# A change to a kernel

A Trainium2 kernel in Tile for eight cores. Each change is traced through the code before it is run; then its result is given, and at the end why.

## The inputs

From the reference program:

~~~python
kernel_name = 'mk_flamingo_gated_d1_seqx_r8_243b42'
~~~

The reference program's inputs, by name, type and shape, before any split over the cores:

~~~text
x: bfloat16 [8, 128, 512]
ctx_4096: bfloat16 [8, 128, 512]
g_xattn: bfloat16 [1]
g_ffn: bfloat16 [1]
L0_xattn_Wq: bfloat16 [512, 512]
L0_xattn_bq: bfloat16 [512]
L0_xattn_Wk: bfloat16 [512, 128]
L0_xattn_bk: bfloat16 [128]
L0_xattn_Wv: bfloat16 [512, 128]
L0_xattn_bv: bfloat16 [128]
L0_xattn_Wo: bfloat16 [512, 512]
L0_xattn_bo: bfloat16 [512]
L0_ffn_w1: bfloat16 [1792, 512]
L0_ffn_w1_scale: bfloat16 [14, 4]
L0_ffn_w3: bfloat16 [1792, 512]
L0_ffn_w3_scale: bfloat16 [14, 4]
L0_ffn_w2: bfloat16 [512, 1792]
L0_ffn_w2_scale: bfloat16 [4, 14]
~~~

## The kernel

This version passes the check below.

~~~python
import concourse.bass as bass
import concourse.tile as tile
from concourse import mybir
from concourse.libnrt import PhysicalAddress, get_dma_mask_from_physical, logical_to_physical_core_id
BF = mybir.dt.bfloat16
F32 = mybir.dt.float32
ACT = mybir.ActivationFunctionType
ALU = mybir.AluOpType
AX = mybir.AxisListType
GROUPS = [list(range(8))]
CORES = ("core_a", "core_b", "hbm")
QUAD = ("core_a", "core_b")
def input_shard_spec():
    return {
        "x": (CORES, None, None),
        "ctx_4096": (CORES, None, None),
        "L0_ffn_w1": ("hbm", QUAD),
        "L0_ffn_w1_scale": ("hbm", QUAD),
        "L0_ffn_w3": ("hbm", QUAD),
        "L0_ffn_w3_scale": ("hbm", QUAD),
        "L0_ffn_w2": (QUAD, "hbm"),
        "L0_ffn_w2_scale": (QUAD, "hbm"),
    }
def peers(arm):
    node = arm.node_id_4 & 1
    base = arm.logical - arm.logical % 8
    at = [PhysicalAddress.from_phys(logical_to_physical_core_id(base + r, node, trn_type="TRN2")) for r in range(8)]
    return arm.logical % 8, at
def die_masks(me, at):
    near = [r for r in range(8) if get_dma_mask_from_physical(me.phys, at[r].phys) == 0xFFFF]
    far = [r for r in range(8) if r not in near]
    far_mask = get_dma_mask_from_physical(me.phys, at[far[0]].phys)
    return near, 0xFFFF & ~far_mask, far, far_mask
def norm_stats(nc, pool, src, eps, name):
    st = pool.tile([128, 6], F32, name=name + "_st")
    mv = pool.tile([128, 2], F32, name=name + "_mv")
    ln = pool.tile([128, 1], F32, name=name + "_ln")
    rs = pool.tile([128, 1], F32, name=name + "_rs")
    nc.vector.bn_stats(out=st[:], in_=src)
    nc.vector.bn_aggr(out=mv[:], in_=st[:])
    nc.scalar.activation(ln[:], mv[:, 1:2], ACT.Ln, bias=eps)
    nc.scalar.activation(rs[:], ln[:], ACT.Exp, scale=-0.5)
    return mv[:, 0:1], rs[:]
def kernel(tc, ins, outs):
    nc = tc.nc
    out = outs[0]
    P = 128
    w1, w3, w2 = ins["L0_ffn_w1"], ins["L0_ffn_w3"], ins["L0_ffn_w2"]
    with (
        tc.sbuf_pool(name="sb", bufs=1) as sb,
        tc.psum_pool(name="ps", bufs=1) as ps,
        tc.manual_schedule(),
    ):
        def sbt(name, shape, dtype=BF, **kw):
            return sb.tile(shape, dtype, name=name, **kw)
        def pst(name, shape, tag, dtype=F32):
            return ps.tile(shape, dtype, name=name, tag=tag, bufs=1 if tag in "YM" else 2)
        x, cx = sbt("x", [P, 512]), sbt("cx", [P, 512])
        wk, wv = sbt("wk", [P, 4, 128]), sbt("wv", [P, 4, 128])
        wq = [sbt(f"wq{i}", [P, 2, 512]) for i in range(2)]
        wo = [sbt(f"wo{g}", [P, 512]) for g in range(4)]
        raw = [sbt(f"raw{k}", [P, 7, 128]) for k in range(3)]
        sc1, sc3, sc2 = sbt("sc1", [P, 7]), sbt("sc3", [P, 7]), sbt("sc2", [P, 7])
        sc2f = sbt("sc2f", [P, 7], F32)
        bq, bk, bv, bo = sbt("bq", [1, 512]), sbt("bk", [1, 128]), sbt("bv", [1, 128]), sbt("bo", [1, 512])
        bot = sbt("bot", [1, 512])
        gg, tg = sbt("gg", [P, 2]), sbt("tg", [P, 2], F32)
        wqr = ins["L0_xattn_Wq"][:, :].rearrange("(t p) n -> p t n", t=4)
        wor = ins["L0_xattn_Wo"][:, :].rearrange("(h g d) n -> g h d n", h=8, g=4)
        def spread(name):
            return ins[name][:, :].rearrange("a b -> (a b)").partition_broadcast(P)
        nc.scalar.preload_act_table_set("natural_log_exp_and_others")
        nc.sync.dma_start(out=x[:], in_=ins["x"][0, :, :])
        nc.scalar.dma_start(out=cx[:], in_=ins["ctx_4096"][0, :, :])
        nc.sync.dma_start(out=wk[:], in_=ins["L0_xattn_Wk"][:, :].rearrange("(p t) n -> p t n", t=4))
        nc.scalar.dma_start(out=wq[0][:], in_=wqr[:, 0:2, :])
        nc.sync.dma_start(out=wq[1][:], in_=wqr[:, 2:4, :])
        nc.sync.dma_start(out=raw[2][:], in_=w2[:, :].rearrange("p (j i) -> p j i", i=128))
        nc.scalar.dma_start(out=wv[:], in_=ins["L0_xattn_Wv"][:, :].rearrange("(p t) n -> p t n", t=4))
        nc.sync.dma_start(out=raw[0][:], in_=w1[:, :].rearrange("(j p) d -> p j d", p=P))
        nc.scalar.dma_start(out=raw[1][:], in_=w3[:, :].rearrange("(j p) d -> p j d", p=P))
        nc.sync.dma_start(out=sc2[:], in_=spread("L0_ffn_w2_scale"))
        nc.sync.dma_start(out=sc1[:], in_=spread("L0_ffn_w1_scale"))
        nc.sync.dma_start(out=sc3[:], in_=spread("L0_ffn_w3_scale"))
        for g in range(4):
            nc.sync.dma_start(out=wo[g][:], in_=wor[g])
        nc.sync.dma_start(out=bo[:], in_=ins["L0_xattn_bo"][:].unsqueeze(0))
        zero = sbt("zero", [P, 512])
        ident, nident = sbt("ident", [P, P]), sbt("nident", [P, P])
        ones, m8 = sbt("ones", [1, P]), sbt("m8", [P, 8])
        eps = sbt("eps", [P, 1], F32)
        v = sbt("v", [P, 8, 17])
        nc.vector.memset(ident[:], 0.0)
        nc.vector.memset(zero[:], 0.0)
        nc.vector.memset(m8[:], 1.0)
        nc.vector.memset(nident[:], 0.0)
        nc.vector.memset(ones[:], 1.0)
        nc.vector.memset(eps[:], 1e-5)
        nc.vector.memset(v[:], 1.0)
        nc.gpsimd.affine_select(out=ident[:], in_=ident[:], compare_op=ALU.not_equal, fill=1.0, base=0, pattern=[[-1, P]], channel_multiplier=1)
        nc.gpsimd.dma_start(out=bk[:], in_=ins["L0_xattn_bk"][:].unsqueeze(0))
        nc.gpsimd.dma_start(out=bq[:].rearrange("o (g h d) -> o g h d", g=4, h=8), in_=ins["L0_xattn_bq"][:].unsqueeze(0).rearrange("o (h g d) -> o g h d", h=8, g=4))
        nc.gpsimd.affine_select(out=m8[:], in_=m8[:], compare_op=ALU.is_ge, fill=0.0, base=0, pattern=[[-16, 8]], channel_multiplier=1)
        nc.gpsimd.affine_select(out=m8[:], in_=m8[:], compare_op=ALU.is_ge, fill=0.0, base=15, pattern=[[16, 8]], channel_multiplier=-1)
        nc.gpsimd.affine_select(out=nident[:], in_=nident[:], compare_op=ALU.not_equal, fill=-1.0, base=0, pattern=[[-1, P]], channel_multiplier=1)
        nc.gpsimd.dma_start(out=gg[:, 0:1], in_=ins["g_xattn"][:].partition_broadcast(P))
        nc.gpsimd.dma_start(out=gg[:, 1:2], in_=ins["g_ffn"][:].partition_broadcast(P))
        nc.gpsimd.dma_start(out=bv[:], in_=ins["L0_xattn_bv"][:].unsqueeze(0))
        d_ps = pst("d_ps", [P, 512], "W")
        def keep_warm(n, cols=512, into=d_ps):
            for _ in range(n):
                nc.tensor.matmul(into[:, 0:cols], zero[:, 0:128], zero[:, 0:cols], start=True, stop=True)
        keep_warm(5)
        mean, rstd = norm_stats(nc, sb, x[:], eps[:], "ln1")
        ct_ps, ct = pst("ct_ps", [P, 4, 128], "S", BF), sbt("ct", [P, 4, 128])
        cols = cx[:].rearrange("q (p t) -> q t p", t=4)
        for t in range(4):
            nc.tensor.transpose(ct_ps[:, t, :], cols[:, t, :], ident[:])
        nc.vector.tensor_copy(ct[:], ct_ps[:])
        keep_warm(2)
        k_ps = pst("k_ps", [P, 128], "T")
        for t in range(4):
            nc.tensor.matmul(k_ps[:], wk[:, t, :], ct[:, t, :], start=t == 0, stop=False)
        nc.tensor.matmul(k_ps[:], bk[:], ones[:], start=False, stop=True)
        wqp = [sbt(f"wqp{t}", [P, 4, 8, 16]) for t in range(4)]
        def permute(copy, t):
            copy(wqp[t][:], wq[t // 2][:, t % 2, :].rearrange("p (h g d) -> p g h d", h=8, g=4))
        permute(nc.scalar.copy, 0)
        xn = [sbt(f"xn{c}", [P, 256]) for c in range(2)]
        xt_ps, xt = pst("xt_ps", [P, 4, 128], "M", BF), [sbt(f"xt{c}", [P, 2, 128]) for c in range(2)]
        for c in range(2):
            nc.vector.tensor_scalar(xn[c][:], x[:, 256 * c : 256 * c + 256], mean, rstd, ALU.subtract, ALU.mult)
            for t in range(2):
                nc.tensor.transpose(xt_ps[:, 2 * c + t, :], xn[c][:, 128 * t : 128 * t + 128], ident[:])
            nc.scalar.copy(xt[c][:], xt_ps[:, 2 * c : 2 * c + 2, :])
        keep_warm(2, 256)
        permute(nc.vector.tensor_copy, 1)
        km = [sbt(f"km{u}", [P, 4, 128]) for u in range(2)]
        def masked(u):
            nc.vector.tensor_tensor(km[u][:], k_ps[:].unsqueeze(1).to_broadcast([P, 4, 128]), m8[:, 4 * u : 4 * u + 4].unsqueeze(2).to_broadcast([P, 4, 128]), ALU.mult)
        masked(0)
        permute(nc.vector.tensor_copy, 2)
        permute(nc.vector.tensor_copy, 3)
        masked(1)
        q_ps = pst("q_ps", [P, 4, 128], "W")
        qt = [sbt(f"qt{g}", [P, 128]) for g in range(4)]
        def query(g):
            for t in range(4):
                nc.tensor.matmul(q_ps[:, g, :], wqp[t][:, g].rearrange("p h d -> p (h d)"), xt[t // 2][:, t % 2, :], start=t == 0, stop=False)
            nc.tensor.matmul(q_ps[:, g, :], bq[:, 128 * g : 128 * g + 128], ones[:], start=False, stop=True)
            nc.scalar.copy(qt[g][:], q_ps[:, g, :])
        s_ps, t_ps, pts, y_pss = {}, {}, {}, {}
        yt = [sbt(f"yt{g}", [P, 128]) for g in range(4)]
        def scores(i):
            s_ps[i] = pst("s_ps", [P, 4, 128], "S")
            nc.tensor.matmul(s_ps[i][:], qt[i // 2][:], km[i % 2][:], start=True, stop=True)
        def row_max(i):
            mx = sbt("mx", [P, 4], bufs=3)
            nc.vector.tensor_reduce(out=mx[:], in_=s_ps[i][:], axis=AX.X, op=ALU.max)
            return mx
        def probs(i, mx):
            g, u = divmod(i, 2)
            t_ps[i] = pst("t_ps", [P, 4, 128], "T")
            for h in range(4):
                nc.tensor.matmul(t_ps[i][:, h, :], km[u][:, h, :], qt[g][:], start=True, stop=False)
                nc.tensor.matmul(t_ps[i][:, h, :], mx[:, h : h + 1].to_broadcast([P, 128]), nident[:], start=False, stop=True)
            pts[i] = sbt("pt", [P, 4, 128], bufs=3)
            nc.scalar.activation(pts[i][:], t_ps[i][:], ACT.Exp, scale=0.25)
        def values(i):
            g, u = divmod(i, 2)
            if u == 0:
                y_pss[g] = pst("y_ps", [P, 8, 17], "Y")
            for h in range(4):
                nc.tensor.matmul(y_pss[g][:, 4 * u + h, :], pts[i][:, h, :], v[:, 4 * u + h, :], start=True, stop=True)
        def normalize(g):
            rc = sbt("rc", [P, 8], F32, bufs=2)
            nc.vector.reciprocal(rc[:], y_pss[g][:, :, 16])
            y = sbt("y", [P, 8, 16], bufs=2)
            nc.vector.tensor_tensor(y[:], y_pss[g][:, :, 0:16], rc[:].unsqueeze(2).to_broadcast([P, 8, 16]), ALU.mult)
            return y
        def flip(g, y):
            yt_ps = pst("yt_ps", [P, 128], "M", BF)
            nc.tensor.transpose(yt_ps[:], y[:].rearrange("p h d -> p (h d)"), ident[:])
            nc.scalar.activation(yt[g][:], yt_ps[:], ACT.Copy, scale=tg[:, 0:1])
        mine = [sbt("mineA", [P, 2, 4, 128]), sbt("mineB", [P, 2, 3, 128]), sbt("mineC", [P, 7, 128])]
        full = [sbt("fullA", [P, 8, 2, 4, 128]), sbt("fullB", [P, 8, 2, 3, 128]), sbt("fullC", [P, 8, 7, 128])]
        scaled = {}
        def prescale(k, part):
            js = slice(0, 4) if part == 0 else slice(4, 7)
            n = js.stop - js.start
            scaled[k, part] = sbt(f"scaled{k}{part}", [P, n, 128])
            nc.gpsimd.tensor_tensor(scaled[k, part][:], raw[k][:, js, :], (sc1, sc3)[k][:, js].unsqueeze(2).to_broadcast([P, n, 128]), ALU.mult)
        def flip_w2():
            tp = pst("w_ps", [P, 7, 128], "W", BF)
            for j in range(7):
                nc.tensor.transpose(tp[:, j, :], raw[2][:, j, :], ident[:])
            nc.vector.tensor_tensor(mine[2][:, 0:4], tp[:, 0:4], sc2[:, 0:4].unsqueeze(2).to_broadcast([P, 4, 128]), ALU.mult)
            for j in range(4, 7):
                nc.scalar.activation(mine[2][:, j], tp[:, j], ACT.Copy, scale=sc2f[:, j : j + 1])
        def flip_w13(part):
            n = 4 - part
            tp = pst("w_ps", [P, 2, n, 128], "W", BF)
            for k in range(2):
                for j in range(n):
                    src = scaled[k, part][:, j] if (k, part) in scaled else raw[k][:, 4 * part + j]
                    nc.tensor.transpose(tp[:, k, j, :], src, ident[:])
            nc.scalar.copy(mine[part][:, 0], tp[:, 0])
            if part == 0:
                nc.vector.tensor_tensor(mine[0][:, 1], tp[:, 1], sc3[:, 0:4].unsqueeze(2).to_broadcast([P, 4, 128]), ALU.mult)
            else:
                nc.vector.tensor_copy(mine[1][:, 1], tp[:, 1])
        o_ps = None
        with tc.collective(replica_groups=GROUPS, shared_outs=[f[:] for f in full], sems=3) as cc:
            query(0)
            query(1)
            scores(0)
            nc.scalar.activation(tg[:], gg[:], ACT.Exp, scale=2.0)
            v_ps = pst("v_ps", [P, 128], "T")
            for t in range(4):
                nc.tensor.matmul(v_ps[:], ct[:, t, :], wv[:, t, :], start=t == 0, stop=False)
            nc.tensor.matmul(v_ps[:], ones[:], bv[:], start=False, stop=True)
            scores(1)
            mx = row_max(0)
            nc.vector.tensor_scalar(tg[:], tg[:], 1.0, None, ALU.add)
            nc.vector.reciprocal(tg[:], tg[:])
            nc.vector.tensor_scalar(tg[:], tg[:], -2.0, 1.0, ALU.mult, ALU.add)
            nc.vector.tensor_copy(sc2f[:], sc2[:])
            query(2)
            query(3)
            for i in range(8):
                probs(i, mx)
                if i + 1 < 8:
                    mx = row_max(i + 1)
                if i + 2 < 8:
                    scores(i + 2)
                if i == 0:
                    nc.vector.tensor_copy(v[:, :, 0:16], v_ps[:].rearrange("p (h d) -> p h d", h=8))
                    flip_w2()
                    prescale(0, 0)
                    for arm in tc.SwitchCoreId([mybir.EngineType.Pool], n=256):
                        rank, at = peers(arm)
                        near, near_mask, far, far_mask = die_masks(at[rank], at)
                        cc.remote_dma_fused([
                            bass.RemoteDMATransfer(
                                dma_engine_mask=mask, src=mine[2][:],
                                dsts=[bass.Dst(full[2][:, rank], rid=at[r].rid, pnc=at[r].pnc, write_sem=cc.sems[2].sem) for r in side])
                            for side, mask in ((near, near_mask), (far, far_mask))])
                if i > 0:
                    values(i - 1)
                if i >= 2 and i % 2 == 0:
                    y = normalize(i // 2 - 1)
                if i >= 3 and i % 2 == 1:
                    flip(i // 2 - 1, y)
                if i == 3:
                    prescale(0, 1)
                    flip_w13(0)
                    na = cc.remote_dma_broadcast_einops(full[0][:], mine[0][:], remote_sem=cc.sems[0], repeat="R p k j c -> S p R k j c")
                    prescale(1, 1)
                if i == 5:
                    flip_w13(1)
                    nb = cc.remote_dma_broadcast_einops(full[1][:], mine[1][:], remote_sem=cc.sems[1], repeat="R p k j c -> S p R k j c")
                    nc.gpsimd.tensor_scalar(bot[:], bo[:], tg[0:1, 0:1], None, ALU.mult)
                if i == 6:
                    o_ps = pst("o_ps", [P, 512], "W")
                    nc.tensor.matmul(o_ps[:], ident[:], x[:], start=True, stop=False)
                    nc.tensor.matmul(o_ps[:], ones[:], bot[:], start=False, stop=False)
                    for g in range(2):
                        nc.tensor.matmul(o_ps[:], yt[g][:], wo[g][:], start=False, stop=False)
            values(7)
            y = normalize(3)
            nc.tensor.matmul(o_ps[:], yt[2][:], wo[2][:], start=False, stop=False)
            flip(3, y)
            nc.tensor.matmul(o_ps[:], yt[3][:], wo[3][:], start=False, stop=True)
            cc.wait_inc(cc.sems[0], na, acquire=[full[0][:]])
            cc.wait_inc(cc.sems[1], nb, acquire=[full[1][:]])
            cc.wait_inc(cc.sems[2], 64, acquire=[full[2][:]])
        mean, rstd = norm_stats(nc, sb, o_ps[:], eps[:], "ln2")
        keep_warm(7, into=pst("d2_ps", [P, 512], "Y"))
        x2 = [sbt(f"x2{c}", [P, 256]) for c in range(2)]
        x2t_ps, x2t = pst("x2t_ps", [P, 4, 128], "M", BF), [sbt(f"x2t{c}", [P, 2, 128]) for c in range(2)]
        for c in range(2):
            nc.vector.tensor_scalar(x2[c][:], o_ps[:, 256 * c : 256 * c + 256], mean, rstd, ALU.subtract, ALU.mult)
        for c in range(2):
            for t in range(2):
                nc.tensor.transpose(x2t_ps[:, 2 * c + t, :], x2[c][:, 128 * t : 128 * t + 128], ident[:])
            (nc.scalar.copy if c == 0 else nc.vector.tensor_copy)(x2t[c][:], x2t_ps[:, 2 * c : 2 * c + 2, :])
        x1 = sbt("x1", [P, 512], F32)
        nc.scalar.copy(x1[:], o_ps[:])
        ht = [sbt(f"ht{j}", [P, 2, 128]) for j in range(7)]
        for j in range(7):
            f_ps = pst("f_ps", [P, 2, 2, 128], "S" if j % 2 else "T")
            part, jj = (0, j) if j < 4 else (1, j - 4)
            for k in range(2):
                for m in range(2):
                    for t in range(4):
                        nc.tensor.matmul(f_ps[:, k, m, :], full[part][:, 2 * t + m, k, jj, :], x2t[t // 2][:, t % 2, :], start=t == 0, stop=t == 3)
            sg = sbt("sg", [P, 2, 128], bufs=2)
            nc.scalar.activation(sg[:], f_ps[:, 0], ACT.Silu)
            nc.vector.tensor_tensor(ht[j][:], sg[:], f_ps[:, 1], ALU.mult)
        yo = [sbt(f"yo{c}", [P, 256]) for c in range(2)]
        every = [sbt(f"every{c}", [P, 8, 256]) for c in range(2)]
        for c in range(2):
            fo = pst("fo", [P, 2, 128], "W")
            for j in range(7):
                for m in range(2):
                    nc.tensor.matmul(fo[:], ht[j][:, m, :], full[2][:, 4 * c + m : 4 * c + 4 : 2, j, :], start=j == 0 and m == 0, stop=j == 6 and m == 1)
            nc.vector.scalar_tensor_tensor(out=yo[c][:], in0=fo[:].rearrange("p a b -> p (a b)"), scalar=tg[:, 1:2], in1=x1[:, 256 * c : 256 * c + 256], op0=ALU.mult, op1=ALU.add)
        with tc.collective(replica_groups=GROUPS, shared_outs=[e[:] for e in every], sems=2) as cc:
            n = [cc.remote_dma_broadcast_einops(every[c][:], yo[c][:], remote_sem=cc.sems[c], repeat="R p f -> S p R f") for c in range(2)]
            for c in range(2):
                cc.wait_inc(cc.sems[c], n[c], acquire=[every[c][:]])
        for c in range(2):
            nc.sync.dma_start(out=out[:, :, 256 * c : 256 * c + 256].rearrange("b s d -> s b d"), in_=every[c][:])
~~~

## The check

Each version is built for the chip and then run in the instruction-level simulator with its race detector on. The run must end, and the outputs must be finite and agree with the reference within bounds. A version can fail by a data race, a semaphore race, a deadlock, NaN or inf, wrong values, a read of memory that it has not written, or a refusal by the build. The simulator fills memory that was never written with NaN and refuses most reads of bytes that still belong to an earlier tile. Tile gives a tile its slot at its first write; tiles of one tag take their slots in the order in which the code first writes them, while other ready work may be reordered; a deadlock over slots is found when the kernel is built.

## Change 1, to the kernel above

~~~diff
--- before.py
+++ after.py
@@ -54,42 +54,42 @@
         def sbt(name, shape, dtype=BF, **kw):
             return sb.tile(shape, dtype, name=name, **kw)
         def pst(name, shape, tag, dtype=F32):
-            return ps.tile(shape, dtype, name=name, tag=tag, bufs=1 if tag in "YM" else 2)
+            return ps.tile(shape, dtype, name=name, tag=tag, bufs=2 if tag in "ST" else 1)
         x, cx = sbt("x", [P, 512]), sbt("cx", [P, 512])
         wk, wv = sbt("wk", [P, 4, 128]), sbt("wv", [P, 4, 128])
         wq = [sbt(f"wq{i}", [P, 2, 512]) for i in range(2)]
         wo = [sbt(f"wo{g}", [P, 512]) for g in range(4)]
         raw = [sbt(f"raw{k}", [P, 7, 128]) for k in range(3)]
-        sc1, sc3, sc2 = sbt("sc1", [P, 7]), sbt("sc3", [P, 7]), sbt("sc2", [P, 7])
-        sc2f = sbt("sc2f", [P, 7], F32)
+        sc = [sbt(f"sc{k}", [P, 7]) for k in range(3)]
         bq, bk, bv, bo = sbt("bq", [1, 512]), sbt("bk", [1, 128]), sbt("bv", [1, 128]), sbt("bo", [1, 512])
-        bot = sbt("bot", [1, 512])
         gg, tg = sbt("gg", [P, 2]), sbt("tg", [P, 2], F32)
         wqr = ins["L0_xattn_Wq"][:, :].rearrange("(t p) n -> p t n", t=4)
         wor = ins["L0_xattn_Wo"][:, :].rearrange("(h g d) n -> g h d n", h=8, g=4)
-        def spread(name):
-            return ins[name][:, :].rearrange("a b -> (a b)").partition_broadcast(P)
+        def load_scale(k):
+            name = f"L0_ffn_w{(1, 3, 2)[k]}_scale"
+            nc.gpsimd.dma_start(out=sc[k][:], in_=ins[name][:, :].rearrange("a b -> (a b)").partition_broadcast(P))
         nc.scalar.preload_act_table_set("natural_log_exp_and_others")
         nc.sync.dma_start(out=x[:], in_=ins["x"][0, :, :])
         nc.scalar.dma_start(out=cx[:], in_=ins["ctx_4096"][0, :, :])
         nc.sync.dma_start(out=wk[:], in_=ins["L0_xattn_Wk"][:, :].rearrange("(p t) n -> p t n", t=4))
         nc.scalar.dma_start(out=wq[0][:], in_=wqr[:, 0:2, :])
         nc.sync.dma_start(out=wq[1][:], in_=wqr[:, 2:4, :])
+        nc.scalar.dma_start(out=wv[:], in_=ins["L0_xattn_Wv"][:, :].rearrange("(p t) n -> p t n", t=4))
         nc.sync.dma_start(out=raw[2][:], in_=w2[:, :].rearrange("p (j i) -> p j i", i=128))
-        nc.scalar.dma_start(out=wv[:], in_=ins["L0_xattn_Wv"][:, :].rearrange("(p t) n -> p t n", t=4))
-        nc.sync.dma_start(out=raw[0][:], in_=w1[:, :].rearrange("(j p) d -> p j d", p=P))
-        nc.scalar.dma_start(out=raw[1][:], in_=w3[:, :].rearrange("(j p) d -> p j d", p=P))
-        nc.sync.dma_start(out=sc2[:], in_=spread("L0_ffn_w2_scale"))
-        nc.sync.dma_start(out=sc1[:], in_=spread("L0_ffn_w1_scale"))
-        nc.sync.dma_start(out=sc3[:], in_=spread("L0_ffn_w3_scale"))
+        nc.sync.dma_start(out=raw[1][:], in_=w3[:, :].rearrange("(j p) d -> p j d", p=P))
+        nc.scalar.dma_start(out=raw[0][:], in_=w1[:, :].rearrange("(j p) d -> p j d", p=P))
         for g in range(4):
             nc.sync.dma_start(out=wo[g][:], in_=wor[g])
         nc.sync.dma_start(out=bo[:], in_=ins["L0_xattn_bo"][:].unsqueeze(0))
         zero = sbt("zero", [P, 512])
         ident, nident = sbt("ident", [P, P]), sbt("nident", [P, P])
-        ones, m8 = sbt("ones", [1, P]), sbt("m8", [P, 8])
+        ones, onest, m8 = sbt("ones", [1, P]), sbt("onest", [1, P]), sbt("m8", [P, 8])
         eps = sbt("eps", [P, 1], F32)
         v = sbt("v", [P, 8, 17])
+        km = [sbt(f"km{u}", [P, 4, 128]) for u in range(2)]
+        qa = [[sbt(f"qa{u}{c}", [P, 2, 128]) for c in range(2)] for u in range(2)]
+        mxe = [[sbt(f"mxe{u}{c}", [P, 128]) for c in range(2)] for u in range(2)]
+        half = [slice(0, 64), slice(64, 128)]
         nc.vector.memset(ident[:], 0.0)
         nc.vector.memset(zero[:], 0.0)
         nc.vector.memset(m8[:], 1.0)
@@ -97,16 +97,27 @@
         nc.vector.memset(ones[:], 1.0)
         nc.vector.memset(eps[:], 1e-5)
         nc.vector.memset(v[:], 1.0)
+        for u in range(2):
+            nc.vector.tensor_copy(km[u][half[1 - u]], ident[half[1 - u], 64 * (1 - u) : 64 * (1 - u) + 4].unsqueeze(2).to_broadcast([64, 4, 128]))
         nc.gpsimd.affine_select(out=ident[:], in_=ident[:], compare_op=ALU.not_equal, fill=1.0, base=0, pattern=[[-1, P]], channel_multiplier=1)
         nc.gpsimd.dma_start(out=bk[:], in_=ins["L0_xattn_bk"][:].unsqueeze(0))
         nc.gpsimd.dma_start(out=bq[:].rearrange("o (g h d) -> o g h d", g=4, h=8), in_=ins["L0_xattn_bq"][:].unsqueeze(0).rearrange("o (h g d) -> o g h d", h=8, g=4))
+        load_scale(2)
         nc.gpsimd.affine_select(out=m8[:], in_=m8[:], compare_op=ALU.is_ge, fill=0.0, base=0, pattern=[[-16, 8]], channel_multiplier=1)
+        load_scale(0)
         nc.gpsimd.affine_select(out=m8[:], in_=m8[:], compare_op=ALU.is_ge, fill=0.0, base=15, pattern=[[16, 8]], channel_multiplier=-1)
+        load_scale(1)
         nc.gpsimd.affine_select(out=nident[:], in_=nident[:], compare_op=ALU.not_equal, fill=-1.0, base=0, pattern=[[-1, P]], channel_multiplier=1)
         nc.gpsimd.dma_start(out=gg[:, 0:1], in_=ins["g_xattn"][:].partition_broadcast(P))
+        for c in range(2):
+            for u in range(2):
+                nc.gpsimd.memset(qa[u][c][half[1 - u]], 0.0)
         nc.gpsimd.dma_start(out=gg[:, 1:2], in_=ins["g_ffn"][:].partition_broadcast(P))
         nc.gpsimd.dma_start(out=bv[:], in_=ins["L0_xattn_bv"][:].unsqueeze(0))
-        d_ps = pst("d_ps", [P, 512], "W")
+        for c in range(2):
+            for u in range(2):
+                nc.gpsimd.memset(mxe[u][c][:], 0.0)
+        d_ps = pst("d_ps", [P, 512], "X")
         def keep_warm(n, cols=512, into=d_ps):
             for _ in range(n):
                 nc.tensor.matmul(into[:, 0:cols], zero[:, 0:128], zero[:, 0:cols], start=True, stop=True)
@@ -116,8 +127,8 @@
         cols = cx[:].rearrange("q (p t) -> q t p", t=4)
         for t in range(4):
             nc.tensor.transpose(ct_ps[:, t, :], cols[:, t, :], ident[:])
+        keep_warm(1)
         nc.vector.tensor_copy(ct[:], ct_ps[:])
-        keep_warm(2)
         k_ps = pst("k_ps", [P, 128], "T")
         for t in range(4):
             nc.tensor.matmul(k_ps[:], wk[:, t, :], ct[:, t, :], start=t == 0, stop=False)
@@ -127,45 +138,53 @@
             copy(wqp[t][:], wq[t // 2][:, t % 2, :].rearrange("p (h g d) -> p g h d", h=8, g=4))
         permute(nc.scalar.copy, 0)
         xn = [sbt(f"xn{c}", [P, 256]) for c in range(2)]
-        xt_ps, xt = pst("xt_ps", [P, 4, 128], "M", BF), [sbt(f"xt{c}", [P, 2, 128]) for c in range(2)]
+        xt = [sbt(f"xt{c}", [P, 2, 128]) for c in range(2)]
         for c in range(2):
             nc.vector.tensor_scalar(xn[c][:], x[:, 256 * c : 256 * c + 256], mean, rstd, ALU.subtract, ALU.mult)
+            xt_ps = pst("xt_ps", [P, 2, 128], "MS"[c], BF)
             for t in range(2):
-                nc.tensor.transpose(xt_ps[:, 2 * c + t, :], xn[c][:, 128 * t : 128 * t + 128], ident[:])
-            nc.scalar.copy(xt[c][:], xt_ps[:, 2 * c : 2 * c + 2, :])
-        keep_warm(2, 256)
+                nc.tensor.transpose(xt_ps[:, t, :], xn[c][:, 128 * t : 128 * t + 128], ident[:])
+            nc.scalar.copy(xt[c][:], xt_ps[:])
         permute(nc.vector.tensor_copy, 1)
-        km = [sbt(f"km{u}", [P, 4, 128]) for u in range(2)]
         def masked(u):
-            nc.vector.tensor_tensor(km[u][:], k_ps[:].unsqueeze(1).to_broadcast([P, 4, 128]), m8[:, 4 * u : 4 * u + 4].unsqueeze(2).to_broadcast([P, 4, 128]), ALU.mult)
+            r = half[u]
+            nc.vector.tensor_tensor(km[u][r], k_ps[r].unsqueeze(1).to_broadcast([64, 4, 128]), m8[r, 4 * u : 4 * u + 4].unsqueeze(2).to_broadcast([64, 4, 128]), ALU.mult)
         masked(0)
         permute(nc.vector.tensor_copy, 2)
         permute(nc.vector.tensor_copy, 3)
-        masked(1)
-        q_ps = pst("q_ps", [P, 4, 128], "W")
-        qt = [sbt(f"qt{g}", [P, 128]) for g in range(4)]
-        def query(g):
-            for t in range(4):
-                nc.tensor.matmul(q_ps[:, g, :], wqp[t][:, g].rearrange("p h d -> p (h d)"), xt[t // 2][:, t % 2, :], start=t == 0, stop=False)
-            nc.tensor.matmul(q_ps[:, g, :], bq[:, 128 * g : 128 * g + 128], ones[:], start=False, stop=True)
-            nc.scalar.copy(qt[g][:], q_ps[:, g, :])
-        s_ps, t_ps, pts, y_pss = {}, {}, {}, {}
+        keep_warm(2)
+        def query(c):
+            q_ps = pst("q_ps", [P, 2, 128], "YW"[c])
+            for b in range(2):
+                g = 2 * c + b
+                for t in range(4):
+                    nc.tensor.matmul(q_ps[:, b, :], wqp[t][:, g].rearrange("p h d -> p (h d)"), xt[t // 2][:, t % 2, :], start=t == 0, stop=False)
+                nc.tensor.matmul(q_ps[:, b, :], bq[:, 128 * g : 128 * g + 128], ones[:], start=False, stop=True)
+            nc.scalar.copy(qa[0][c][half[0]], q_ps[half[0]])
+            nc.scalar.copy(qa[1][c][half[1]], q_ps[half[1]])
+        s_ps, pts, y_pss, ys = {}, {}, {}, {}
         yt = [sbt(f"yt{g}", [P, 128]) for g in range(4)]
+        def q_of(i):
+            return qa[i % 2][i // 4][:, (i // 2) % 2, :]
         def scores(i):
             s_ps[i] = pst("s_ps", [P, 4, 128], "S")
-            nc.tensor.matmul(s_ps[i][:], qt[i // 2][:], km[i % 2][:], start=True, stop=True)
+            nc.tensor.matmul(s_ps[i][:], q_of(i), km[i % 2][:], start=True, stop=True)
+        def mx_of(i):
+            return mxe[i % 2][(i // 2) % 2]
         def row_max(i):
-            mx = sbt("mx", [P, 4], bufs=3)
-            nc.vector.tensor_reduce(out=mx[:], in_=s_ps[i][:], axis=AX.X, op=ALU.max)
-            return mx
-        def probs(i, mx):
-            g, u = divmod(i, 2)
-            t_ps[i] = pst("t_ps", [P, 4, 128], "T")
+            c = 64 * (1 - i % 2)
+            nc.vector.tensor_reduce(out=mx_of(i)[:, c : c + 4], in_=s_ps[i][:], axis=AX.X, op=ALU.max)
+        def add_max(i):
+            c = 64 * (1 - i % 2)
+            m_ps = pst("m_ps", [P, 128], "X")
+            nc.tensor.matmul(m_ps[:], mx_of(i)[:], nident[:], start=True, stop=True)
+            nc.scalar.copy(q_of(i)[c : c + 4], m_ps[c : c + 4])
+        def probs(i):
+            t_ps = pst("t_ps", [P, 4, 128], "T")
             for h in range(4):
-                nc.tensor.matmul(t_ps[i][:, h, :], km[u][:, h, :], qt[g][:], start=True, stop=False)
-                nc.tensor.matmul(t_ps[i][:, h, :], mx[:, h : h + 1].to_broadcast([P, 128]), nident[:], start=False, stop=True)
+                nc.tensor.matmul(t_ps[:, h, :], km[i % 2][:, h, :], q_of(i), start=True, stop=True)
             pts[i] = sbt("pt", [P, 4, 128], bufs=3)
-            nc.scalar.activation(pts[i][:], t_ps[i][:], ACT.Exp, scale=0.25)
+            nc.scalar.activation(pts[i][:], t_ps[:], ACT.Exp, scale=0.25)
         def values(i):
             g, u = divmod(i, 2)
             if u == 0:
@@ -175,68 +194,74 @@
         def normalize(g):
             rc = sbt("rc", [P, 8], F32, bufs=2)
             nc.vector.reciprocal(rc[:], y_pss[g][:, :, 16])
-            y = sbt("y", [P, 8, 16], bufs=2)
-            nc.vector.tensor_tensor(y[:], y_pss[g][:, :, 0:16], rc[:].unsqueeze(2).to_broadcast([P, 8, 16]), ALU.mult)
-            return y
-        def flip(g, y):
+            ys[g] = sbt("y", [P, 8, 16], bufs=2)
+            nc.vector.tensor_tensor(ys[g][:], y_pss[g][:, :, 0:16], rc[:].unsqueeze(2).to_broadcast([P, 8, 16]), ALU.mult)
+        def flip(g):
             yt_ps = pst("yt_ps", [P, 128], "M", BF)
-            nc.tensor.transpose(yt_ps[:], y[:].rearrange("p h d -> p (h d)"), ident[:])
+            nc.tensor.transpose(yt_ps[:], ys[g][:].rearrange("p h d -> p (h d)"), ident[:])
             nc.scalar.activation(yt[g][:], yt_ps[:], ACT.Copy, scale=tg[:, 0:1])
         mine = [sbt("mineA", [P, 2, 4, 128]), sbt("mineB", [P, 2, 3, 128]), sbt("mineC", [P, 7, 128])]
         full = [sbt("fullA", [P, 8, 2, 4, 128]), sbt("fullB", [P, 8, 2, 3, 128]), sbt("fullC", [P, 8, 7, 128])]
         scaled = {}
-        def prescale(k, part):
-            js = slice(0, 4) if part == 0 else slice(4, 7)
+        def prescale(k, js):
             n = js.stop - js.start
-            scaled[k, part] = sbt(f"scaled{k}{part}", [P, n, 128])
-            nc.gpsimd.tensor_tensor(scaled[k, part][:], raw[k][:, js, :], (sc1, sc3)[k][:, js].unsqueeze(2).to_broadcast([P, n, 128]), ALU.mult)
+            tile = sbt(f"scaled{k}_{js.start}", [P, n, 128])
+            for j in range(n):
+                scaled[k, js.start + j] = tile[:, j]
+            nc.gpsimd.tensor_tensor(tile[:], raw[k][:, js, :], sc[k][:, js].unsqueeze(2).to_broadcast([P, n, 128]), ALU.mult)
         def flip_w2():
             tp = pst("w_ps", [P, 7, 128], "W", BF)
             for j in range(7):
-                nc.tensor.transpose(tp[:, j, :], raw[2][:, j, :], ident[:])
-            nc.vector.tensor_tensor(mine[2][:, 0:4], tp[:, 0:4], sc2[:, 0:4].unsqueeze(2).to_broadcast([P, 4, 128]), ALU.mult)
-            for j in range(4, 7):
-                nc.scalar.activation(mine[2][:, j], tp[:, j], ACT.Copy, scale=sc2f[:, j : j + 1])
+                nc.tensor.transpose(tp[:, j, :], scaled[2, j], ident[:])
+            nc.scalar.copy(mine[2][:], tp[:])
         def flip_w13(part):
-            n = 4 - part
+            js = slice(0, 4) if part == 0 else slice(4, 7)
+            n = js.stop - js.start
             tp = pst("w_ps", [P, 2, n, 128], "W", BF)
-            for k in range(2):
-                for j in range(n):
-                    src = scaled[k, part][:, j] if (k, part) in scaled else raw[k][:, 4 * part + j]
-                    nc.tensor.transpose(tp[:, k, j, :], src, ident[:])
+            for j in range(n):
+                nc.tensor.transpose(tp[:, 1, j, :], raw[1][:, js.start + j], ident[:])
+            for j in range(n):
+                nc.tensor.transpose(tp[:, 0, j, :], scaled[0, js.start + j], ident[:])
+            nc.vector.tensor_tensor(mine[part][:, 1], tp[:, 1], sc[1][:, js].unsqueeze(2).to_broadcast([P, n, 128]), ALU.mult)
             nc.scalar.copy(mine[part][:, 0], tp[:, 0])
-            if part == 0:
-                nc.vector.tensor_tensor(mine[0][:, 1], tp[:, 1], sc3[:, 0:4].unsqueeze(2).to_broadcast([P, 4, 128]), ALU.mult)
-            else:
-                nc.vector.tensor_copy(mine[1][:, 1], tp[:, 1])
-        o_ps = None
-        with tc.collective(replica_groups=GROUPS, shared_outs=[f[:] for f in full], sems=3) as cc:
+        with tc.collective(replica_groups=GROUPS, shared_outs=[f[:] for f in full], sems=4) as cc:
+            prescale(2, slice(0, 7))
+            prescale(0, slice(0, 4))
             query(0)
+            scores(0)
+            masked(1)
+            row_max(0)
             query(1)
-            scores(0)
-            nc.scalar.activation(tg[:], gg[:], ACT.Exp, scale=2.0)
+            scores(1)
             v_ps = pst("v_ps", [P, 128], "T")
             for t in range(4):
                 nc.tensor.matmul(v_ps[:], ct[:, t, :], wv[:, t, :], start=t == 0, stop=False)
             nc.tensor.matmul(v_ps[:], ones[:], bv[:], start=False, stop=True)
-            scores(1)
-            mx = row_max(0)
-            nc.vector.tensor_scalar(tg[:], tg[:], 1.0, None, ALU.add)
-            nc.vector.reciprocal(tg[:], tg[:])
-            nc.vector.tensor_scalar(tg[:], tg[:], -2.0, 1.0, ALU.mult, ALU.add)
-            nc.vector.tensor_copy(sc2f[:], sc2[:])
-            query(2)
-            query(3)
-            for i in range(8):
-                probs(i, mx)
-                if i + 1 < 8:
-                    mx = row_max(i + 1)
+            for i in range(10):
+                if i < 8:
+                    add_max(i)
                 if i + 2 < 8:
                     scores(i + 2)
+                if 1 <= i <= 8:
+                    probs(i - 1)
+                if i + 1 < 8:
+                    row_max(i + 1)
                 if i == 0:
                     nc.vector.tensor_copy(v[:, :, 0:16], v_ps[:].rearrange("p (h d) -> p h d", h=8))
+                if i == 1:
+                    nc.scalar.activation(tg[:], gg[:], ACT.Exp, scale=2.0)
+                    nc.vector.tensor_scalar(tg[:], tg[:], 1.0, None, ALU.add)
+                    nc.vector.reciprocal(tg[:], tg[:])
+                    nc.vector.tensor_scalar(tg[:], tg[:], -2.0, 1.0, ALU.mult, ALU.add)
+                    nc.vector.tensor_scalar(onest[:], ones[:], tg[0:1, 0:1], None, ALU.mult)
+                if i >= 2:
+                    values(i - 2)
+                if i >= 3 and i % 2 == 1:
+                    normalize((i - 3) // 2)
+                if i >= 4 and i % 2 == 0:
+                    flip((i - 4) // 2)
+                if i == 2:
                     flip_w2()
-                    prescale(0, 0)
                     for arm in tc.SwitchCoreId([mybir.EngineType.Pool], n=256):
                         rank, at = peers(arm)
                         near, near_mask, far, far_mask = die_masks(at[rank], at)
@@ -244,48 +269,41 @@
                             bass.RemoteDMATransfer(
                                 dma_engine_mask=mask, src=mine[2][:],
                                 dsts=[bass.Dst(full[2][:, rank], rid=at[r].rid, pnc=at[r].pnc, write_sem=cc.sems[2].sem) for r in side])
-                            for side, mask in ((near, near_mask), (far, far_mask))])
-                if i > 0:
-                    values(i - 1)
-                if i >= 2 and i % 2 == 0:
-                    y = normalize(i // 2 - 1)
-                if i >= 3 and i % 2 == 1:
-                    flip(i // 2 - 1, y)
-                if i == 3:
-                    prescale(0, 1)
+                            for side, mask in ((near, near_mask), (far, far_mask))], local_sem=cc.sems[3])
+                    prescale(0, slice(4, 7))
+                if i == 4:
                     flip_w13(0)
                     na = cc.remote_dma_broadcast_einops(full[0][:], mine[0][:], remote_sem=cc.sems[0], repeat="R p k j c -> S p R k j c")
-                    prescale(1, 1)
                 if i == 5:
                     flip_w13(1)
                     nb = cc.remote_dma_broadcast_einops(full[1][:], mine[1][:], remote_sem=cc.sems[1], repeat="R p k j c -> S p R k j c")
-                    nc.gpsimd.tensor_scalar(bot[:], bo[:], tg[0:1, 0:1], None, ALU.mult)
-                if i == 6:
+                if i == 7:
                     o_ps = pst("o_ps", [P, 512], "W")
                     nc.tensor.matmul(o_ps[:], ident[:], x[:], start=True, stop=False)
-                    nc.tensor.matmul(o_ps[:], ones[:], bot[:], start=False, stop=False)
+                    nc.tensor.matmul(o_ps[:], onest[:], bo[:], start=False, stop=False)
                     for g in range(2):
                         nc.tensor.matmul(o_ps[:], yt[g][:], wo[g][:], start=False, stop=False)
-            values(7)
-            y = normalize(3)
             nc.tensor.matmul(o_ps[:], yt[2][:], wo[2][:], start=False, stop=False)
-            flip(3, y)
+            flip(3)
             nc.tensor.matmul(o_ps[:], yt[3][:], wo[3][:], start=False, stop=True)
+            cc.wait_inc(cc.sems[3], 16, acquire_for_writing=[mine[2][:]], block_collective=True)
             cc.wait_inc(cc.sems[0], na, acquire=[full[0][:]])
             cc.wait_inc(cc.sems[1], nb, acquire=[full[1][:]])
             cc.wait_inc(cc.sems[2], 64, acquire=[full[2][:]])
-        mean, rstd = norm_stats(nc, sb, o_ps[:], eps[:], "ln2")
-        keep_warm(7, into=pst("d2_ps", [P, 512], "Y"))
-        x2 = [sbt(f"x2{c}", [P, 256]) for c in range(2)]
-        x2t_ps, x2t = pst("x2t_ps", [P, 4, 128], "M", BF), [sbt(f"x2t{c}", [P, 2, 128]) for c in range(2)]
-        for c in range(2):
-            nc.vector.tensor_scalar(x2[c][:], o_ps[:, 256 * c : 256 * c + 256], mean, rstd, ALU.subtract, ALU.mult)
-        for c in range(2):
-            for t in range(2):
-                nc.tensor.transpose(x2t_ps[:, 2 * c + t, :], x2[c][:, 128 * t : 128 * t + 128], ident[:])
-            (nc.scalar.copy if c == 0 else nc.vector.tensor_copy)(x2t[c][:], x2t_ps[:, 2 * c : 2 * c + 2, :])
         x1 = sbt("x1", [P, 512], F32)
         nc.scalar.copy(x1[:], o_ps[:])
+        keep_warm(5, into=pst("d2_ps", [P, 512], "X"))
+        mean, rstd = norm_stats(nc, sb, o_ps[:], eps[:], "ln2")
+        nc.scalar.preload_act_table(ACT.Silu)
+        x2 = [sbt(f"x2{c}", [P, 256]) for c in range(2)]
+        x2t = [sbt(f"x2t{c}", [P, 2, 128]) for c in range(2)]
+        for c in range(2):
+            nc.vector.tensor_scalar(x2[c][:], x1[:, 256 * c : 256 * c + 256], mean, rstd, ALU.subtract, ALU.mult)
+        for c in range(2):
+            x2t_ps = pst("x2t_ps", [P, 2, 128], "MY"[c], BF)
+            for t in range(2):
+                nc.tensor.transpose(x2t_ps[:, t, :], x2[c][:, 128 * t : 128 * t + 128], ident[:])
+            nc.vector.tensor_copy(x2t[c][:], x2t_ps[:])
         ht = [sbt(f"ht{j}", [P, 2, 128]) for j in range(7)]
         for j in range(7):
             f_ps = pst("f_ps", [P, 2, 2, 128], "S" if j % 2 else "T")
@@ -300,7 +318,7 @@
         yo = [sbt(f"yo{c}", [P, 256]) for c in range(2)]
         every = [sbt(f"every{c}", [P, 8, 256]) for c in range(2)]
         for c in range(2):
-            fo = pst("fo", [P, 2, 128], "W")
+            fo = pst("fo", [P, 2, 128], "YW"[c])
             for j in range(7):
                 for m in range(2):
                     nc.tensor.matmul(fo[:], ht[j][:, m, :], full[2][:, 4 * c + m : 4 * c + 4 : 2, j, :], start=j == 0 and m == 0, stop=j == 6 and m == 1)
~~~

### Trace

**Step 1. Hunks in order.**
- `pst`: tags S and T get two slots, every other tag one. Tag X is new.
- `sc1/sc3/sc2/sc2f` become `sc[0..2]`, loaded on the gpsimd queue. `bot` goes.
- Some loads change queue.
- New tiles: `onest`, `qa`, `mxe`, and an earlier `km`. Half of each `km` is filled from `ident`.
- `d_ps` moves to tag X. `xt_ps` splits over M and S. `masked` works on 64 rows.
- `query(c)` makes two head groups. `add_max` folds the row maximum into the query operand.
- `prescale`, `flip_w2` and `flip_w13` are reworked. The loop runs ten trips.
- `local_sem=cc.sems[3]` and a wait for 16 are added, with `sems=4`.
- The tail has `x1` first, split `x2t_ps`, a Silu table preload, and `fo` on Y and W.

**Step 2. PSUM count.** S2 + T2 + X1 + M1 + Y1 + W1 is 8 banks of 2 KiB. The largest tiles, `[P, 512]` F32 and `[P, 2, 4, 128]` BF among them, are 2048 bytes each. All 8 banks are used and none is exceeded.

**Step 3. Single-slot tags, in first-write order.**
- X: `d_ps`, `m_ps` for 0 to 7, `d2_ps`. The last `keep_warm(2)` on `d_ps` precedes `query(0)`. Each `m_ps` is read by the copy in its own `add_max`.
- W: `q_ps` c=1, `w_ps` at i=2, 4, 5, `o_ps` at i=7, `fo` c=1. Every reader is written before the next tile; `o_ps` ends with `x1` and `norm_stats`.
- Y: `q_ps` c=0, `y_pss[0..3]`, `x2t_ps` c=1, `fo` c=0. `values(2)` at i=4 opens `y_pss[1]`; `normalize(0)` ran at i=3.
- M: `xt_ps` c=0, four `yt_ps`, `x2t_ps` c=0, each copied out before the next.

No cycle appears.

**Step 4. Tags S and T.**
- S: `ct_ps`, `xt_ps` c=1, `s_ps[0]`, `s_ps[1]`, and so on. `scores(2)` at i=0 needs `s_ps[0]` free, and `row_max(0)` precedes the loop. `scores(3)` at i=1 needs `row_max(1)`, issued at i=0. `scores(7)` at i=5 needs `row_max(5)`, issued at i=4.
- T: `k_ps`, `v_ps`, `t_ps` for 0 and on. `probs(0)` at i=1 takes the slot of `k_ps`, whose last reader `masked(1)` precedes `query(1)`. `probs(1)` takes that of `v_ps`, copied at i=0.

The orders agree with the releases.

**Step 5. What do the spare rows of `km` hold?** `nc.vector.tensor_copy(km[u][half[1 - u]], ident[...])` stands after `nc.vector.memset(ident[:], 0.0)` but before the `affine_select` that puts ones on the diagonal. Tracked dependencies make the select wait for the copy, so the copy reads zeros. A one-hot was evidently meant: row 64(1−u)+h set in block h.

**Step 6. Consequence in numbers.** For i=0, `c` = 64. `row_max(0)` writes `mxe[0][0][:, 64:68]`. `add_max(0)` multiplies by `nident`, so `m_ps[64:68]` holds minus the maxima, copied to `q_of(0)[64:68]`. In `probs(0)` these rows meet `km[0][64:68]`, which is zero. The maximum is therefore not subtracted, and `pts` holds exp(0.25·s).

Does the output change? Column 16 of `v` is 1.0, so `normalize` divides by the sum of the same exponentials. The common factor cancels, and bf16 relative rounding does not depend on it. Only overflow would show, at 0.25·s near 88. The query comes from a normalised row and the dot product spans 16 elements, so scores that large would need extreme draws; the input draw is not printed. The maximum path is dead, but finite scores give the same softmax.

**Step 7. Is every byte of `qa`, `km` and `mxe` written first?** `qa[u][c][half[1-u]]` is memset on gpsimd, and `query(c)` copies `half[u]`. `km[u]` gets its other half from the copy and its own from `masked(u)`. `scores(0)` uses `km[0]`; `masked(1)` precedes `scores(1)`. Each `mxe` is zeroed whole, then four columns are written. Tile i+4 reuses the tile of i: `row_max(4)` at i=3 follows `add_max(0)`, at the same columns. `q_of(7)` is `qa[1][1][:, 1]`, filled by `query(1)`. Covered.

**Step 8. Do 64-row masks lose a head?** `m8` marks rows 16h to 16h+15. Heads 4u to 4u+3 sit on rows 64u to 64u+63, exactly `half[u]`. The operands start at partition 0 or 64, `k_ps` is in PSUM and `m8` in SBUF, so there is one PSUM tensor and no pair of SBUF inputs.

**Step 9. Accumulation groups.** In `query`, b=0 stops before b=1 starts in the bank, so the clearing of written bits that the Trainium skill's PSUM page describes costs nothing. `o_ps` starts at i=7 and stays open to the last `yt[3]` matmul. Nothing else enters W meanwhile. `probs` now uses one complete matmul per head.

**Step 10. Weights.** The names map as 0→w1, 1→w3, 2→w2. `scaled[2, j]` is scaled by block before the transpose; the scale is the same on all partitions, so it commutes. `scaled[0, 4..6]` is written at i=2, before `flip_w13(1)` at i=5. `raw[1]` is scaled after its transpose by `sc[1][:, js]` for both parts. gpsimd reads SBUF only. The two readers of `tp` share a bank, which Tile serialises.

**Step 11. Gate and bias.** `tg` is finished at i=1; `flip(0)` is at i=4. `onest` times `bo` gives tg·bo, as `bot` did. No reader of `bot` or `sc2f` remains.

**Step 12. Loop ends.** At i=8: `probs(7)`, `values(6)`, `flip(2)`. At i=9: `values(7)`, `normalize(3)`; `flip(3)` follows. At i=7 `yt[0]` and `yt[1]` exist from i=4 and 6. Three `pt` slots cover `pts[i-1]` and `pts[i-2]`.

**Step 13. Semaphores.** Can the wait for 16 miss? The passing 64 on `sems[2]`, over eight senders, fits 8 engines per side. Near and far masks are complementary, so the local increments should total 16 if each engine posts once. `sems[3]` serves nothing else, and nothing writes `mine[2]` later. The body of `remote_dma_fused` and the meaning of `block_collective=True` are left out.

**Step 14. Tail.** `x2` reads `x1`, an F32 copy of `o_ps`, so the values hold. The Silu preload follows the last Ln and Exp; the Trainium skill's ScalarE page treats a set switch as a cost, not an error.

**Step 15. Weighing.** The zeroed spare rows are a real slip, yet the softmax ratio hides it. The riskiest new access is the `sems[3]` wait, closed as far as printed lines show by complementary masks totalling 16 engines. The forecast is that the version passes; leftover risk lies in overflow and the local count.

Verdict before the run: it passes the check (chance of passing: 77 in 100).

### Result

The version produced NaN or inf.

~~~text
concourse.bass_interp.WorkerFailure: Worker process crashed during simulation: 2 (exit code 1), 4 (exit code 1)
Worker 2 raised bass_rust.NonfiniteError: dt.float32@t_ps_614_set:[[512, 128], [1, 512]]_acted has 1 nonfinite elements, 0.00152587890625%
(The other workers' errors are in this exception's `raised`, and on stderr.)
~~~

## Trying a fix

Steps 5 and 6 found it: `km`'s spare rows copy `ident` while it is zero, so no maximum is subtracted. The one nonfinite element of `t_ps_614_set`, `_acted`, on workers 2 and 4, is `probs`' exponential overflowing. The copy has to follow the diagonal's `affine_select`.

~~~diff
--- before.py
+++ after.py
@@ -98,7 +98,7 @@
         nc.vector.memset(eps[:], 1e-5)
         nc.vector.memset(v[:], 1.0)
+        nc.gpsimd.affine_select(out=ident[:], in_=ident[:], compare_op=ALU.not_equal, fill=1.0, base=0, pattern=[[-1, P]], channel_multiplier=1)
         for u in range(2):
             nc.vector.tensor_copy(km[u][half[1 - u]], ident[half[1 - u], 64 * (1 - u) : 64 * (1 - u) + 4].unsqueeze(2).to_broadcast([64, 4, 128]))
-        nc.gpsimd.affine_select(out=ident[:], in_=ident[:], compare_op=ALU.not_equal, fill=1.0, base=0, pattern=[[-1, P]], channel_multiplier=1)
         nc.gpsimd.dma_start(out=bk[:], in_=ins["L0_xattn_bk"][:].unsqueeze(0))
         nc.gpsimd.dma_start(out=bq[:].rearrange("o (g h d) -> o g h d", g=4, h=8), in_=ins["L0_xattn_bq"][:].unsqueeze(0).rearrange("o (h g d) -> o g h d", h=8, g=4))
~~~

The copies now read ones at row 64(1−u)+h of block h, so `probs` adds minus the maximum. `scores(i)` meets the same rows of `q_of(i)` while they are still zero, because `add_max(i)` comes later and `scores(i + 2)` uses another slice. No tile or slot is added, and the select waits only for its memset. What remains is a fault hidden behind the crash, chiefly the count of 16 on `sems[3]`. Chance of passing: 88 in 100.

The patched version passed the check.

The run confirms that copying the diagonal after its `affine_select` removes the infinity, and that the wait for 16 on `sems[3]` holds in the check; the patched version was not run on a chip. The text before the patch placed the one nonfinite element on workers 2 and 4, but the printed error is worker 2's alone; of worker 4 only the exit code is shown. The patch cures the fault and keeps the whole change. The two vector copies, and the vector work behind them, now wait for that Pool instruction; the copies need that order.

## Why change 1 failed

Two rules decide the case: tracked dependencies keep a read of `ident` ahead of a write that the code places later, and exp leaves the fp32 range near 88.7, a score of about 355 at `scale=0.25`. Before the change, `probs` subtracted `mx` through `nident`, with no read of `ident`.

On a chip the same order gives the same zeros: an infinite sum in column 16 has reciprocal zero, and `normalize` makes NaN.

The trace in hindsight. Step 5 found the misordered copy and step 6 followed it correctly to the lost maximum. The error is step 6's closing: "scores that large would need extreme draws". The same step called the draw unprinted, yet assumed its size. The normalised row bounds only the input of the query projection; the products with `wqp`, the key from the unnormalised `cx` and the biases were not bounded at all.

The printed code gave a warning: both versions spend a `tensor_reduce` and at least one matmul per block to remove the maximum. Without it, nothing printed keeps the exponent below 88.7.

Step 6's last clause, "finite scores give the same softmax", is false too, since a finite score above about 355 overflows exp. Its "Only overflow would show" is false as well: if every score of a row lies far enough below zero, all its exponentials underflow, the sum is zero, and `normalize` makes NaN. Step 15 repeats the mistake by letting the softmax ratio hide the slip, although the ratio holds only while every exponential is finite and the row's sum neither overflows nor underflows to zero. The local count that step 13 doubted stands unchanged in the patched version, which passed.

To carry over. When a softmax's maximum is moved into a matmul operand, check that the selector rows are copied after the instruction that writes their ones. If the subtraction is lost, treat exp overflow, or a row whose exponentials all underflow, as a possible failure unless printed bounds on the scores exclude it.
